# A change to a kernel

A Trainium2 kernel in raw Bass. Each change is traced through the code before it is run; then its result is given, and at the end why.

## The kernel

This version passes the check below. Parts that the changes do not touch are left out, as marked.

~~~python
import numpy as np
import concourse.bass as bass
from concourse import mybir
from contextlib import ExitStack
fp32 = mybir.dt.float32
f32r = mybir.dt.float32r
bf16 = mybir.dt.bfloat16
u16 = mybir.dt.uint16
ALU = mybir.AluOpType
ACT = mybir.ActivationFunctionType
AX = mybir.AxisListType
NB, SC, D = 8, 1601, 512
NEG = -1.0e30
VEC = {"ln_w": 0, "ln_b": 4, "s_q": 8, "s_qx": 12, "s_k": 16, "s_v": 20, "qln_w": 24, "qln_b": 25,
       "kln_w": 26, "kln_b": 27, "qxln_w": 28, "qxln_b": 29, "kxln_w": 30, "kxln_b": 31,
       "smooth": 32, "conv": 64, "norm_w": 320}
NVEC = 321
ROW = {"dt_bias": 0, "a_log": 32, "wq": 64, "wqx": 65, "wk": 66, "wv": 67, "pin": 68, "pw": 69}
NROW = 134
KIND = (0, 0, 0, 0, 1, 1, 1, 1, 2, 2, 3, 3)
TILES = [(128 * i, 128) for i in range(12)] + [(1536, 65)]
SCALE = 1.0 / float(np.sqrt(128.0))
class Steps:
    def __init__(self, sem):
        self.sem, self.n = sem, 0
# ... lines 26 to 31 left out
        self.sem, self.base = sem, base
    def at(self, n):
        return self.sem, self.base + n
def program(nc, x_in, vec_in, row_in, const_in, wattn_in, wk_in, wv_in, ctxt_in, ctxr_in, ctxn_in, wproj_in,
            wqkv_in, wz_in, wba_in, wout_in, gate_in, moe_in, out):
    top = ExitStack()
    with top:
        def sem(name):
            return top.enter_context(nc.semaphore(name))
        def sems(name, n):
            return [sem(f"{name}{i}") for i in range(n)]
        def stack_sb(stack):
            return lambda name, shape, dt=fp32: stack.enter_context(nc.sbuf_tensor(name, shape, dt))
        def dram(name, shape):
            return nc.dram_tensor(name, shape, fp32, kind="Internal").ap()
# ... lines 47 to 52 left out
        sb = stack_sb(top)
# ... lines 54 to 56 left out
        ident, ubd, negm = (cst[:, i, :] for i in range(3))
# ... lines 58 to 65 left out
        ps = top.enter_context(nc.psum_tensor("ps", [128, 4096], fp32))
        def bank(i, n=1):
            return ps[:, 512 * i:512 * (i + n)]
        def three(pe, dst, lh, ll, rh, rl, first, last):
            pe.matmul(dst, lh, rh, start=first, stop=False)
            pe.matmul(dst, lh, rl, start=False, stop=False)
            return pe.matmul(dst, ll, rh, start=False, stop=last)
        dv_step, ac_step, pe_step = sem("dv_step"), sem("ac_step"), sem("pe_step")
        vs, cs, ts = Steps(dv_step), Steps(ac_step), Steps(pe_step)
        d_x, d_vec, d_row, d_cst = sem("d_x"), sem("d_vec"), sem("d_row"), sem("d_cst")
        consts_set = sem("consts_set")
        s12 = ExitStack()
# ... lines 78 to 384 left out
        S = bank(0, 4).rearrange("p (g q t) -> p g q t", g=8, q=4)[:, :, 0:4:3, :]
# ... lines 386 to 491 left out
        kn_ac, kn_dv, k_turned, k_out = sem("kn_ac"), sem("kn_dv"), sem("k_turned"), sem("k_out")
        scored, neg_max, p_exp, p_turned = sem("scored"), sem("neg_max"), sem("p_exp"), sem("p_turned")
        p_high, p_low, pv_done, pc_out = sem("p_high"), sem("p_low"), sem("pv_done"), sem("pc_out")
        pc_turned, pcT_out, xo_done, xo_out = sem("pc_turned"), sem("pcT_out"), sem("xo_done"), sem("xo_out")
        KSET = [(0, 2, 6)[(i + 2) % 3] for i in range(13)]
        def ctxn_load(sp, n):
            b, i = divmod(n, 13)
            o, w = TILES[i]
            if n >= 2:
                sp.wait_ge(cn_low, n - 1)
            if b > 0 and i < 2:
                sp.wait_ge(p_turned, 32 * b)
            sp.dma_start(cnr[0:w, n % 2, :], ctxn_in[b, o:o + w, :]).then_inc(d_cn[n % 2], 16)
        def qb_load(sp, b):
            if b > 0:
                sp.wait_ge(scored, 16 * b)
            sp.dma_start(qb[:, :, :].rearrange("p g (h s) -> p g h s", h=2), qx_d[b]).then_inc(d_qb, 16)
# ... lines 509 to 512 left out
        def s3_sp(sp):
# ... lines 514 to 519 left out
            ctxn_load(sp, 0)
# ... lines 521 to 921 left out
        cat_y, cat_q, pw_high, pw_split, attn_out = sem("cat_y"), sem("cat_q"), sem("pw_high"), sem("pw_split"), sem("attn_out")
        pw_used = sem("pw_used")
# ... lines 924 to 971 left out
        res_var, res_rs, res_norm, res_turned = sem("res_var"), sem("res_rs"), sem("res_norm"), sem("res_turned")
        half_high, half_low = sem("half_high"), sem("half_low")
        def res_first_dv(dv, i, t):
            dv.wait_ge(dv_step, t)
            t = vs(dv.bn_stats(bns[:, i, 0, :], x[:, i, :]))
            dv.wait_ge(dv_step, t)
            t = vs(dv.bn_aggr(mv[:, i, 0, :], bns[:, i, 0, :]))
            dv.wait_ge(dv_step, t)
            dv.tensor_scalar(nv[:, i, 0:1], mv[:, i, 0, 1:2], 1e-5, None, ALU.add).then_inc(res_var, 1)
        def res_second_dv(dv, n, i, xn):
            dv.wait_ge(res_rs, 4 * n + i + 1)
            dv.tensor_scalar(xn[:, i, :], x[:, i, :], mv[:, i, 0, 0:1], rs[:, i, 0:1],
                             ALU.subtract, ALU.mult).then_inc(res_norm, 1)
        def res_po(po, n):
            for i in range(4):
                po.wait_ge(res_var, 4 * n + i + 1)
                po.tensor_tensor(rs[:, i, 0:1], nv[:, i, 0:1], half[:, 0:1], ALU.pow).then_inc(res_rs, 1)
        def res_turn_pe(pe, n, xn):
            for i in range(4):
                if i == 0:
                    pe.wait_ge(res_var, 4 * n + 4)
                pe.wait_ge(res_norm, 4 * n + i + 1)
                for c in range(4):
                    f = pe.transpose(bank(c)[:, 128 * i:128 * i + 128], xn[:, i, 128 * c:128 * c + 128], ident)
                    if i == 3:
                        f.then_inc(res_turned, 1)
        def halves_ac(ac, n, xh):
            for c in range(4):
                ac.wait_ge(res_turned, 4 * n + (4 if c == 0 else c + 1))
                ac.activation(xh[:, c, :], bank(c), ACT.Copy).then_inc(half_high, 1)
        def halves_dv(dv, n, xh, xl):
            for c in range(4):
                dv.wait_ge(half_high, 4 * n + c + 1)
                dv.tensor_tensor(xl[:, c, :], bank(c), xh[:, c, :].bitcast(fp32), ALU.subtract).then_inc(half_low, 1)
# ... lines 1006 to 1039 left out
        wba = sb5("wba", [128, 4, 64])
# ... lines 1041 to 1058 left out
        wba_high, wba_low, ba_done, baT_out = sem("wba_high"), sem("wba_low"), sem("ba_done"), sem("baT_out")
        ba_turned, gate_exp, gate_add, gate_sp, g_sum = sem("ba_turned"), sem("gate_exp"), sem("gate_add"), sem("gate_sp"), sem("g_sum")
        g_done, ngc_out = sem("g_done"), sem("ngc_out")
        qkv_high, qkv_split, qkv_done = sem("qkv_high"), sem("qkv_split"), sem("qkv_done")
        tap0, conv_out, silu_out, cv_turned = sem("tap0"), sem("conv_out"), sem("silu_out"), sem("cv_turned")
        sq_out, sq_sum, vb_out = sem("sq_out"), sem("sq_sum"), sem("vb_out")
# ... lines 1065 to 1401 left out
        def s6_po(po):
            for step, i, k in delta_order():
                if step == "build":
                    n = 8 * i + k
                    g, b = gb[:, n % 3, 0, :, :], gb[:, n % 3, 1, :, :]
                    po.wait_ge(d_gb[n % 3], 16 * (n // 3 + 1))
                    po.tensor_tensor(g, g, negm.unsqueeze(1).to_broadcast([128, 4, 128]), ALU.add).then_inc(g_masked.sem, 1)
                    po.wait_ge(*kqs_out.at(n + 1))
                    po.tensor_tensor(pair(b), pair(b), kq_of(n, 0), ALU.mult).then_inc(b_scaled.sem, 1)
# ... lines 1411 to 1507 left out
        zr = sb7("zr", [128, 4, 512])
# ... lines 1509 to 1525 left out
        rms_out, gate_done, sz_out = Again(wk_high, 4), Again(wk_low, 4), Again(kx_done, 104)
# ... lines 1527 to 1637 left out
        def s7_dv(dv):
# ... lines 1639 to 1662 left out
            for i in range(4):
# ... lines 1664 to 1666 left out
                if i > 0:
                    res_second_dv(dv, 1, i - 1, zr)
            res_second_dv(dv, 1, 3, zr)
        s8 = ExitStack()
        sb8 = stack_sb(s8)
        yh = sb8("yh", [128, 4, 512], f32r)
        yl = sb8("yl", [128, 4, 512], f32r)
        gw = sb8("gw", [128, 4, 8])
        lgT = sb8("lgT", [128, 512])
        gwh = sb8("gwh", [128, 4, 8], f32r)
        gwl = sb8("gwl", [128, 4, 8], f32r)
        pb = sb8("pb", [128, 4, 8])
        m8 = sb8("m8", [128, 4])
        s8m = sb8("s8m", [128, 4])
        cnt = sb8("cnt", [128, 4, 8])
        later = sb8("later", [128, 8, 8])
        cmp0 = sb8("cmp0", [128, 4, 8, 8])
        cmp1 = sb8("cmp1", [128, 4, 8, 8])
        wf = sb8("wf", [128, 4, 8])
        mr = sb8("mr", [128, 3, 1536])
        mh = sb8("mh", [128, 3, 1536], f32r)
        ml = sb8("ml", [128, 3, 1536], f32r)
        sl = sb8("sl", [128, 2, 512])
        hh = sb8("hh", [128, 2, 512], f32r)
        hl = sb8("hl", [128, 2, 512], f32r)
        s8.close()
        d_gw, d_later, d_out, d_mr = sem("d_gw"), sem("d_later"), sem("d_out"), sems("d_mr", 3)
        mo_high, mo_low, up_done = Again(k_turned, 208), Again(k_out, 208), Again(scored, 128)
        h_silu, h_mul, h_high = Again(neg_max, 64), Again(p_exp, 64), Again(p_turned, 256)
        h_low, down_done, y_done = Again(p_high, 256), Again(p_low, 256), Again(pv_done, 64)
        y_acc, gw_high, gw_low = Again(pc_out, 64), Again(pc_turned, 64), Again(pcT_out, 64)
        lg_done, lgT_out, lg_turned = Again(xo_done, 64), Again(xo_out, 64), Again(cat_y, 8)
        lg_sub, lg_exp = Again(cat_q, 8), Again(pw_high, 8)
        def down_wait(eng, n):
            if n % 8 == 7:
                eng.wait_ge(*y_done.at(4 * (n // 8 + 1)))
            else:
                eng.wait_ge(*down_done.at(n + 1 - n // 8))
        def moe_load(sp, n):
            if n >= 3:
                sp.wait_ge(*mo_low.at(n - 2))
            sp.dma_start(mr[:, n % 3, :], moe_in[n]).then_inc(d_mr[n % 3], 16)
        def s8_sp(sp):
            sp.wait_ge(res_turned, 8)
            sp.dma_start(gw[:, :, :], gate_in).then_inc(d_gw, 16)
            sp.dma_start(later[:, :, :], row_in[:, 70:134].rearrange("p (j k) -> p j k", j=8)).then_inc(d_later, 16)
            for n in range(64):
                moe_load(sp, n)
            sp.wait_ge(*y_acc.at(32))
            sp.dma_start(out.rearrange("(t p) d -> p t d", p=128), x[:, :, :]).then_inc(d_out, 16)
            sp.wait_ge(d_out, 16)
        def split_moe_ac(ac, n):
            ac.wait_ge(d_mr[n % 3], 16 * (n // 3 + 1))
            if n >= 3:
                down_wait(ac, n - 3)
            ac.activation(mh[:, n % 3, :], mr[:, n % 3, :], ACT.Copy).then_inc(mo_high.sem, 1)
        def split_moe_dv(dv, n):
            dv.wait_ge(*mo_high.at(n + 1))
            dv.tensor_tensor(ml[:, n % 3, :], mr[:, n % 3, :], mh[:, n % 3, :].bitcast(fp32), ALU.subtract).then_inc(mo_low.sem, 1)
        def up_pe(pe, n):
            s = n % 2
            pe.wait_ge(*mo_low.at(n + 1))
            if n >= 2:
                pe.wait_ge(*h_mul.at(n - 1))
            for a in range(2):
                for c in range(4):
                    if n == 0 and a == 0:
                        pe.wait_ge(half_low, 8 if c == 0 else 4 + c + 1)
                    o = 512 * a + 128 * c
                    f = three(pe, bank(2 * s + a), mh[:, n % 3, o:o + 128], ml[:, n % 3, o:o + 128], yh[:, c, :], yl[:, c, :],
                              c == 0, c == 3)
            f.then_inc(up_done.sem, 1)
        def s8_pe(pe):
            up_pe(pe, 0)
            for n in range(64):
                s, ex, f8 = n % 2, n // 8, n % 8
                if n + 1 < 64:
                    up_pe(pe, n + 1)
                if n == 0:
                    pe.wait_ge(*gw_low.at(1))
                    for c in range(4):
                        f = three(pe, bank(4)[0:8, :], gwh[:, c, :], gwl[:, c, :], yh[:, c, :], yl[:, c, :], c == 0, c == 3)
                    f.then_inc(lg_done.sem, 1)
                    pe.wait_ge(*lgT_out.at(1))
                    for i in range(4):
                        f = pe.transpose(bank(5)[:, 8 * i:8 * i + 8], lgT[0:8, 128 * i:128 * i + 128], ident[0:8, 0:8])
                    f.then_inc(lg_turned.sem, 1)
                    pe.wait_ge(*lg_sub.at(1))
                pe.wait_ge(*h_low.at(n + 1))
                for i in range(4):
                    if f8 == 0 and n > 0:
                        pe.wait_ge(*y_acc.at(4 * (ex - 1) + i + 1))
                    f = three(pe, bank(4 + i), hh[:, s, 128 * i:128 * i + 128], hl[:, s, 128 * i:128 * i + 128],
                              mh[:, n % 3, 1024:1536], ml[:, n % 3, 1024:1536], f8 == 0, f8 == 7)
                    if f8 == 7:
                        f.then_inc(y_done.sem, 1)
                    elif i == 3:
                        f.then_inc(down_done.sem, 1)
        def up_ac(ac, n):
            s = n % 2
            ac.wait_ge(*up_done.at(n + 1))
            if n >= 2:
                ac.wait_ge(*h_low.at(n - 1))
            ac.activation(sl[:, s, :], bank(2 * s), ACT.Silu).then_inc(h_silu.sem, 1)
            ac.wait_ge(*h_mul.at(n + 1))
            if n >= 2:
                down_wait(ac, n - 2)
            ac.activation(hh[:, s, :], sl[:, s, :], ACT.Copy).then_inc(h_high.sem, 1)
        def up_dv(dv, n):
            s = n % 2
            dv.wait_ge(*h_silu.at(n + 1))
            dv.tensor_tensor(sl[:, s, :], bank(2 * s + 1), sl[:, s, :], ALU.mult).then_inc(h_mul.sem, 1)
            dv.wait_ge(*h_high.at(n + 1))
            dv.tensor_tensor(hl[:, s, :], sl[:, s, :], hh[:, s, :].bitcast(fp32), ALU.subtract).then_inc(h_low.sem, 1)
        def s8_ac(ac):
            halves_ac(ac, 1, yh)
            split_moe_ac(ac, 0)
            up_ac(ac, 0)
            split_moe_ac(ac, 1)
            for n in range(64):
                if n + 2 < 64:
                    split_moe_ac(ac, n + 2)
                if n + 1 < 64:
                    up_ac(ac, n + 1)
                if n == 0:
                    ac.wait_ge(d_gw, 16)
                    ac.activation(gwh[:, :, :], gw[:, :, :], ACT.Copy).then_inc(gw_high.sem, 1)
                    ac.wait_ge(*lg_done.at(1))
                    ac.activation(lgT[0:8, :], bank(4)[0:8, :], ACT.Copy).then_inc(lgT_out.sem, 1)
                    ac.wait_ge(*lg_sub.at(1))
                    ac.activation(pb[:, :, :], pb[:, :, :], ACT.Exp).then_inc(lg_exp.sem, 1)
        def over8(a):
            return a.unsqueeze(2).to_broadcast([128, 4, 8])
        def route_dv(dv):
            dv.wait_ge(*gw_high.at(1))
            dv.tensor_tensor(gwl[:, :, :], gw[:, :, :], gwh[:, :, :].bitcast(fp32), ALU.subtract).then_inc(gw_low.sem, 1)
            lg = bank(5)[:, 0:32].rearrange("p (i k) -> p i k", i=4)
            dv.wait_ge(*lg_turned.at(1))
            t = vs(dv.tensor_reduce(m8[:, :], lg, AX.X, ALU.max))
            dv.wait_ge(dv_step, t)
            dv.tensor_tensor(pb[:, :, :], lg, over8(m8[:, :]), ALU.subtract).then_inc(lg_sub.sem, 1)
            dv.wait_ge(*lg_exp.at(1))
            t = vs(dv.tensor_reduce(s8m[:, :], pb[:, :, :], AX.X, ALU.add))
            dv.wait_ge(dv_step, t)
            t = vs(dv.reciprocal(s8m[:, :], s8m[:, :]))
            dv.wait_ge(dv_step, t)
            t = vs(dv.tensor_tensor(pb[:, :, :], pb[:, :, :], over8(s8m[:, :]), ALU.mult))
            dv.wait_ge(dv_step, t)
            dv.wait_ge(d_later, 16)
            for i in range(4):
                mine = pb[:, i, :].unsqueeze(2).to_broadcast([128, 8, 8])
                other = pb[:, i, :].unsqueeze(1).to_broadcast([128, 8, 8])
                vs(dv.tensor_tensor(cmp0[:, i, :, :], mine, other, ALU.is_lt))
                t = vs(dv.tensor_tensor(cmp1[:, i, :, :], mine, other, ALU.is_equal))
                dv.wait_ge(dv_step, t)
                t = vs(dv.tensor_tensor(cmp1[:, i, :, :], cmp1[:, i, :, :], later[:, :, :], ALU.mult))
                dv.wait_ge(dv_step, t)
                t = vs(dv.tensor_tensor(cmp0[:, i, :, :], cmp0[:, i, :, :], cmp1[:, i, :, :], ALU.add))
            dv.wait_ge(dv_step, t)
            t = vs(dv.tensor_reduce(cnt[:, :, :], cmp0[:, :, :, :], AX.X, ALU.add))
            dv.wait_ge(dv_step, t)
            t = vs(dv.scalar_tensor_tensor(wf[:, :, :], cnt[:, :, :], 1.5, pb[:, :, :], ALU.is_lt, ALU.mult))
            dv.wait_ge(dv_step, t)
            t = vs(dv.tensor_reduce(s8m[:, :], wf[:, :, :], AX.X, ALU.add))
            dv.wait_ge(dv_step, t)
            t = vs(dv.reciprocal(s8m[:, :], s8m[:, :]))
            dv.wait_ge(dv_step, t)
            t = vs(dv.tensor_tensor(wf[:, :, :], wf[:, :, :], over8(s8m[:, :]), ALU.mult))
            dv.wait_ge(dv_step, t)
        def s8_dv(dv):
            halves_dv(dv, 1, yh, yl)
            split_moe_dv(dv, 0)
            up_dv(dv, 0)
            split_moe_dv(dv, 1)
            for n in range(64):
                if n + 2 < 64:
                    split_moe_dv(dv, n + 2)
                if n + 1 < 64:
                    up_dv(dv, n + 1)
                if n == 0:
                    route_dv(dv)
                if n % 8 == 7:
                    ex = n // 8
                    for i in range(4):
                        dv.wait_ge(*y_done.at(4 * ex + i + 1))
                        if ex > 0:
                            dv.wait_ge(*y_acc.at(4 * (ex - 1) + i + 1))
                        dv.scalar_tensor_tensor(x[:, i, :], bank(4 + i), wf[:, i, ex:ex + 1], x[:, i, :],
                                                ALU.mult, ALU.add).then_inc(y_acc.sem, 1)
        block = top.enter_context(nc.Block())
        @block.sync
        def _(sp):
            s1_sp(sp)
            s1b_sp(sp)
            s3_sp(sp)
            s4_sp(sp)
            s5_sp(sp)
            s6_sp(sp)
            s7_sp(sp)
            s8_sp(sp)
        @block.vector
        def _(dv):
            s1_dv(dv)
            s1b_dv(dv)
            s3_dv(dv)
            s4_dv(dv)
            s5_dv(dv)
            s6_dv(dv)
            s7_dv(dv)
            s8_dv(dv)
        @block.scalar
        def _(ac):
            s1_ac(ac)
            s1b_ac(ac)
            s3_ac(ac)
            s4_ac(ac)
            s5_ac(ac)
            s6_ac(ac)
            s7_ac(ac)
            s8_ac(ac)
        @block.gpsimd
        def _(po):
            s1_po(po)
            s3_po(po)
            s4_po(po)
            res_po(po, 0)
            s5_po(po)
            s6_po(po)
            s7_po(po)
            res_po(po, 1)
        @block.tensor
        def _(pe):
            s1_pe(pe)
            s1b_pe(pe)
            s3_pe(pe)
            s4_pe(pe)
            res_turn_pe(pe, 0, xn4)
            s5_pe(pe)
            s6_pe(pe)
            s7_pe(pe)
            res_turn_pe(pe, 1, zr)
            s8_pe(pe)
_ORDER = ["x", "vec", "row", "const", "wattn", "wk", "wv", "ctxt", "ctxr", "ctxn", "wproj",
          "wqkv", "wz", "wba", "wout", "gate", "moe"]
def layout(inputs):
    a = {k: np.asarray(v) for k, v in inputs.items()}
    X = {k[9:]: v for k, v in a.items() if k.startswith("L0_xattn_")}
    A = {k[8:]: v for k, v in a.items() if k.startswith("L0_attn_")}
    M = {k[7:]: v for k, v in a.items() if k.startswith("L0_ffn_")}
# ... lines 1916 to 1934 left out
    up = [M[n].reshape(8, 8, 128, 4, 128).transpose(0, 1, 4, 3, 2).reshape(64, 128, 512) for n in ("w1", "w3")]
    down = M["w2"].reshape(8, 512, 8, 128).transpose(0, 2, 3, 1).reshape(64, 128, 512)
    return {
# ... lines 1938 to 1945 left out
        "moe": np.concatenate(up + [down], axis=2),
    }
def kernel(**inputs):
# ... lines 1949 to 1953 left out
    for name in _ORDER:
        v = np.ascontiguousarray(laid[name])
        arrays["in_" + name] = v
        args.append(nc.dram_tensor("in_" + name, v.shape, mybir.dt.from_np(v.dtype), kind="ExternalInput").ap())
    args.append(nc.dram_tensor("out_0", (512, 512), fp32, kind="ExternalOutput").ap())
# ... lines 1959 to 1962 left out
~~~

## The check

Each version is built for the chip and then run in the instruction-level simulator with its race detector on. The run must end, and the outputs must be finite and agree with the reference within bounds. A version can fail by a data race, a semaphore race, a deadlock, NaN or inf, wrong values, a read of memory that it has not written, or a refusal by the build. The simulator fills memory that was never written with NaN and refuses most reads of bytes that still belong to an earlier tile.

## Change 1, to the kernel above

~~~diff
--- before.py
+++ after.py
@@ -18,6 +18,8 @@
 ROW = {"dt_bias": 0, "a_log": 32, "wq": 64, "wqx": 65, "wk": 66, "wv": 67, "pin": 68, "pw": 69}
 NROW = 134
 KIND = (0, 0, 0, 0, 1, 1, 1, 1, 2, 2, 3, 3)
+NBLK = 15
+ROWW = 521
 TILES = [(128 * i, 128) for i in range(12)] + [(1536, 65)]
 SCALE = 1.0 / float(np.sqrt(128.0))
 class Steps:
@@ -33,7 +35,7 @@
     def at(self, n):
         return self.sem, self.base + n
 def program(nc, x_in, vec_in, row_in, const_in, wattn_in, wk_in, wv_in, ctxt_in, ctxr_in, ctxn_in, wproj_in,
-            wqkv_in, wz_in, wba_in, wout_in, gate_in, moe_in, out):
+            wqkv_in, wz_in, wba_in, wout_in, gate_in, route_in, spare_in, moe_in, out):
     top = ExitStack()
     with top:
         def sem(name):
@@ -50,6 +52,7 @@
         gb_d = dram("gb_d", [2, 128, 128])
         at_d = dram("at_d", [4, 32, 2, 2, 32, 32])
         z_d = dram("z_d", [4, 32, 2, 2, 32, 32])
+        xs_d = dram("xs_d", [NBLK * 128, ROWW])
         sb = stack_sb(top)
         vec = sb("vec", [128, 65])
         row = sb("row", [128, 70])
@@ -74,6 +77,7 @@
         vs, cs, ts = Steps(dv_step), Steps(ac_step), Steps(pe_step)
         d_x, d_vec, d_row, d_cst = sem("d_x"), sem("d_vec"), sem("d_row"), sem("d_cst")
         consts_set = sem("consts_set")
+        d_x0 = sem("d_x0")
         s12 = ExitStack()
         sb12 = stack_sb(s12)
         wvf = sb12("wvf", [128, 4096])
@@ -517,6 +521,10 @@
             sp.wait_ge(d_co[1], 64)
             for n in range(4):
                 sp.wait_ge(d_qx[n], 64)
+            for k in range(4):
+                rows = min(512, 128 * NBLK - 512 * k)
+                sp.dma_start(xs_d[512 * k:512 * k + rows, 0:512], x_in[0:rows, :]).then_inc(d_x0, 16)
+            sp.dma_start(xs_d[:, 512:ROWW], spare_in).then_inc(d_x0, 16)
             ctxn_load(sp, 0)
             ctxn_load(sp, 1)
             qb_load(sp, 0)
@@ -1664,137 +1672,278 @@
                 dv.wait_ge(*out_done.at(29 + i))
                 t = vs(dv.tensor_tensor(x[:, i, :], bank(i), x[:, i, :], ALU.add))
                 res_first_dv(dv, i, t)
-                if i > 0:
-                    res_second_dv(dv, 1, i - 1, zr)
-            res_second_dv(dv, 1, 3, zr)
+                if i == 0:
+                    dv.wait_ge(*gate_done.at(32))
+                else:
+                    res_second_dv(dv, 1, i - 1, xn)
+            res_second_dv(dv, 1, 3, xn)
+        RAW = 5
         s8 = ExitStack()
         sb8 = stack_sb(s8)
-        yh = sb8("yh", [128, 4, 512], f32r)
-        yl = sb8("yl", [128, 4, 512], f32r)
+        xn8 = sb8("xn8", [128, 4, ROWW])
+        xn = xn8[:, :, 0:512]
+        mr = sb8("mr", [128, RAW, 2048])
+        mh = sb8("mh", [128, 6, 2048], f32r)
+        ml = sb8("ml", [128, 6, 2048], f32r)
+        yh, yl = (z[:, 5, :].rearrange("p (c t) -> p c t", c=4) for z in (mh, ml))
+        xs = sb8("xs", [128, 2, ROWW])
+        xTh = sb8("xTh", [128, 2, 4, 128], f32r)
+        xTl = sb8("xTl", [128, 2, 4, 128], f32r)
+        sl = sb8("sl", [128, 2, 512])
+        hh = sb8("hh", [128, 2, 4, 128], f32r)
+        hl = sb8("hl", [128, 2, 4, 128], f32r)
+        yo = sb8("yo", [128, 2, 512])
+        rt = sb8("rt", [128, 272 + NBLK])
         gw = sb8("gw", [128, 4, 8])
         lgT = sb8("lgT", [128, 512])
         gwh = sb8("gwh", [128, 4, 8], f32r)
         gwl = sb8("gwl", [128, 4, 8], f32r)
         pb = sb8("pb", [128, 4, 8])
         m8 = sb8("m8", [128, 4])
-        s8m = sb8("s8m", [128, 4])
         cnt = sb8("cnt", [128, 4, 8])
         later = sb8("later", [128, 8, 8])
         cmp0 = sb8("cmp0", [128, 4, 8, 8])
         cmp1 = sb8("cmp1", [128, 4, 8, 8])
+        sel = sb8("sel", [128, 4, 8])
+        sel2 = sb8("sel2", [128, 4, 2, 8])
+        nblk = sb8("nblk", [128, 8])
+        base = sb8("base", [128, 8])
+        slot = sb8("slot", [128, 4, 8])
+        pick = sb8("pick", [128, 4, 2, 8])
+        posf = sb8("posf", [128, 4, 2])
+        posi = sb8("posi", [128, 4, 2], mybir.dt.int32)
+        cmpj = sb8("cmpj", [128, NBLK, 8])
+        ebf = sb8("ebf", [128, NBLK])
+        ebi = sb8("ebi", [128, NBLK], mybir.dt.int32)
         wf = sb8("wf", [128, 4, 8])
-        mr = sb8("mr", [128, 3, 1536])
-        mh = sb8("mh", [128, 3, 1536], f32r)
-        ml = sb8("ml", [128, 3, 1536], f32r)
-        sl = sb8("sl", [128, 2, 512])
-        hh = sb8("hh", [128, 2, 512], f32r)
-        hl = sb8("hl", [128, 2, 512], f32r)
+        wsum = sb8("wsum", [128, 4])
+        before = sb8("before", [128, 4, 8])
+        total = sb8("total", [128, 8])
+        mine8 = sb8("mine8", [128, NBLK, 8])
+        wmul = sb8("wmul", [128, 2, 8])
+        wrow = sb8("wrow", [128, NBLK])
+        token = sb8("token", [128, NBLK], mybir.dt.int32)
+        warm = sb8("warm", [128, 8])
         s8.close()
-        d_gw, d_later, d_out, d_mr = sem("d_gw"), sem("d_later"), sem("d_out"), sems("d_mr", 3)
-        mo_high, mo_low, up_done = Again(k_turned, 208), Again(k_out, 208), Again(scored, 128)
-        h_silu, h_mul, h_high = Again(neg_max, 64), Again(p_exp, 64), Again(p_turned, 256)
-        h_low, down_done, y_done = Again(p_high, 256), Again(p_low, 256), Again(pv_done, 64)
-        y_acc, gw_high, gw_low = Again(pc_out, 64), Again(pc_turned, 64), Again(pcT_out, 64)
-        lg_done, lgT_out, lg_turned = Again(xo_done, 64), Again(xo_out, 64), Again(cat_y, 8)
-        lg_sub, lg_exp = Again(cat_q, 8), Again(pw_high, 8)
-        def down_wait(eng, n):
-            if n % 8 == 7:
-                eng.wait_ge(*y_done.at(4 * (n // 8 + 1)))
+        d_gw, d_later, d_rt, d_out = sem("d_gw"), sem("d_later"), sem("d_rt"), sem("d_out")
+        d_mr, d_xs, d_sorted, d_acc = sems("d_mr", RAW), sems("d_xs", 2), sem("d_sorted"), sem("d_acc")
+        gw_high, gw_low, lg_done = Again(pc_turned, 64), Again(pcT_out, 64), Again(xo_done, 64)
+        lgT_out, lg_turned, lg_sub, lg_exp = Again(xo_out, 64), Again(cat_y, 8), Again(cat_q, 8), Again(pw_high, 8)
+        sel_out, ranked, pos_out, eb_out = Again(pw_split, 8), Again(attn_out, 4), Again(pw_used, 7), Again(wba_high, 1)
+        mo_high, up_low, down_low = Again(k_turned, 208), Again(k_out, 208), Again(scored, 128)
+        up1_done, up3_done, down_done = Again(neg_max, 64), Again(p_exp, 64), Again(qkv_done, 64)
+        h_silu, h_mul, h_turned = Again(p_turned, 256), Again(p_high, 256), Again(p_low, 256)
+        h_high, h_low, y_out = Again(pv_done, 64), Again(pc_out, 64), Again(qkv_split, 64)
+        xs_turned, xT_high, xT_low, row_kept = Again(tap0, 64), Again(conv_out, 64), Again(silu_out, 64), Again(cv_turned, 64)
+        tagged = Again(sq_out, 32)
+        NU = 2 * NBLK
+        CHUNKS = [c for u in range(NU + 2) for c in ((u, 0), (u, 1), (u - 2, 2)) if 0 <= c[0] < NU]
+        SLOT = {c: q for q, c in enumerate(CHUNKS)}
+        def chunk_consumed(eng, q):
+            u, k = CHUNKS[q]
+            eng.wait_ge(*(up1_done, up3_done, down_done)[k].at(u + 1))
+        def chunk_low(eng, q):
+            u, k = CHUNKS[q]
+            if k == 2:
+                eng.wait_ge(*down_low.at(u + 1))
             else:
-                eng.wait_ge(*down_done.at(n + 1 - n // 8))
-        def moe_load(sp, n):
-            if n >= 3:
-                sp.wait_ge(*mo_low.at(n - 2))
-            sp.dma_start(mr[:, n % 3, :], moe_in[n]).then_inc(d_mr[n % 3], 16)
+                eng.wait_ge(*up_low.at(2 * u + k + 1))
+        def xs_load(sp, j):
+            if j == 0:
+                sp.wait_ge(d_sorted, 128)
+            if j >= 2:
+                sp.wait_ge(*xs_turned.at(j - 1))
+                sp.wait_ge(*row_kept.at(j - 1))
+            sp.dma_start(xs[:, j % 2, :], xs_d[128 * j:128 * j + 128, :]).then_inc(d_xs[j % 2], 16)
         def s8_sp(sp):
             sp.wait_ge(res_turned, 8)
+            sp.dma_start(out.rearrange("(t p) d -> p t d", p=128), x[:, :, :]).then_inc(d_out, 16)
             sp.dma_start(gw[:, :, :], gate_in).then_inc(d_gw, 16)
             sp.dma_start(later[:, :, :], row_in[:, 70:134].rearrange("p (j k) -> p j k", j=8)).then_inc(d_later, 16)
-            for n in range(64):
-                moe_load(sp, n)
-            sp.wait_ge(*y_acc.at(32))
-            sp.dma_start(out.rearrange("(t p) d -> p t d", p=128), x[:, :, :]).then_inc(d_out, 16)
+            sp.dma_start(rt[:, :], route_in).then_inc(d_rt, 16)
+            sp.wait_ge(*eb_out.at(1))
+            expert = {}
+            for q, (u, k) in enumerate(CHUNKS):
+                j = u // 2
+                if j not in expert:
+                    expert[j] = sp.value_load(ebi[0:1, j:j + 1], min_val=0, max_val=7)
+                if q == RAW:
+                    xs_load(sp, 0)
+                    xs_load(sp, 1)
+                if k == 0 and u % 2 == 0 and u >= 2 and u // 2 + 1 < NBLK:
+                    xs_load(sp, u // 2 + 1)
+                if q >= RAW:
+                    chunk_low(sp, q - RAW)
+                sp.dma_start(mr[:, q % RAW, :], moe_in[bass.ds(expert[j] * 6 + (3 * (u % 2) + k), 1), :, :].rearrange("a p n -> (a p) n")
+                             ).then_inc(d_mr[q % RAW], 16)
             sp.wait_ge(d_out, 16)
-        def split_moe_ac(ac, n):
-            ac.wait_ge(d_mr[n % 3], 16 * (n // 3 + 1))
-            if n >= 3:
-                down_wait(ac, n - 3)
-            ac.activation(mh[:, n % 3, :], mr[:, n % 3, :], ACT.Copy).then_inc(mo_high.sem, 1)
-        def split_moe_dv(dv, n):
-            dv.wait_ge(*mo_high.at(n + 1))
-            dv.tensor_tensor(ml[:, n % 3, :], mr[:, n % 3, :], mh[:, n % 3, :].bitcast(fp32), ALU.subtract).then_inc(mo_low.sem, 1)
-        def up_pe(pe, n):
-            s = n % 2
-            pe.wait_ge(*mo_low.at(n + 1))
-            if n >= 2:
-                pe.wait_ge(*h_mul.at(n - 1))
-            for a in range(2):
-                for c in range(4):
-                    if n == 0 and a == 0:
-                        pe.wait_ge(half_low, 8 if c == 0 else 4 + c + 1)
-                    o = 512 * a + 128 * c
-                    f = three(pe, bank(2 * s + a), mh[:, n % 3, o:o + 128], ml[:, n % 3, o:o + 128], yh[:, c, :], yl[:, c, :],
-                              c == 0, c == 3)
-            f.then_inc(up_done.sem, 1)
+            sp.wait_ge(d_acc, 16 * NBLK)
+        def row_add(po, j):
+            po.wait_ge(*y_out.at(j + 1))
+            po.wait_ge(*row_kept.at(j + 1))
+            if j == 0:
+                po.wait_ge(d_out, 16)
+            else:
+                po.wait_ge(d_acc, 16 * j)
+            po.indirect_dma_start(out, bass.IndirectOffsetOnAxis(ap=token[:, j:j + 1], axis=0), yo[:, j % 2, :], None,
+                                  bounds_check=511, oob_is_err=False, compute_op=ALU.add).then_inc(d_acc, 16)
+        def s8_po(po):
+            po.wait_ge(*pos_out.at(1))
+            po.wait_ge(*tagged.at(2))
+            po.wait_ge(res_norm, 8)
+            po.wait_ge(d_x0, 80)
+            for i in range(4):
+                for k in range(2):
+                    po.indirect_dma_start(xs_d[:, :], bass.IndirectOffsetOnAxis(ap=posi[:, i, k:k + 1], axis=0),
+                                          xn8[:, i, :], None).then_inc(d_sorted, 16)
+            for u in range(NU):
+                q = SLOT[u, 2]
+                po.wait_ge(*mo_high.at(q + 1))
+                po.tensor_tensor(ml[:, q % 6, :], mr[:, q % RAW, :], mh[:, q % 6, :].bitcast(fp32), ALU.subtract).then_inc(down_low.sem, 1)
+                if u % 2 == 1 and u >= 5:
+                    row_add(po, (u - 5) // 2)
+            for j in range((NU - 5) // 2, NBLK):
+                row_add(po, j)
+        def up_pe(pe, u, k):
+            j, s = u // 2, u % 2
+            q = SLOT[u, k]
+            chunk_low(pe, q)
+            if k == 0:
+                pe.wait_ge(*xT_low.at(j + 1))
+            if u >= 2:
+                if k == 0:
+                    pe.wait_ge(*h_silu.at(u - 1))
+                else:
+                    pe.wait_ge(*h_mul.at(u - 1))
+            for c in range(4):
+                f = three(pe, bank(2 * s + k), xTh[:, j % 2, c, :], xTl[:, j % 2, c, :],
+                          mh[:, q % 6, 512 * c:512 * c + 512], ml[:, q % 6, 512 * c:512 * c + 512], c == 0, c == 3)
+            f.then_inc((up1_done, up3_done)[k].sem, 1)
+        def h_turn_pe(pe, u):
+            pe.wait_ge(*h_mul.at(u + 1))
+            if u >= 2:
+                pe.wait_ge(*h_low.at(u - 1))
+            for c in range(4):
+                f = pe.transpose(bank(4 + u % 2)[:, 128 * c:128 * c + 128], sl[:, u % 2, 128 * c:128 * c + 128], ident)
+            f.then_inc(h_turned.sem, 1)
+        def xs_turn_pe(pe, j):
+            pe.wait_ge(d_xs[j % 2], 16 * (j // 2 + 1))
+            if j > 0:
+                pe.wait_ge(*xT_low.at(j))
+            for c in range(4):
+                f = pe.transpose(bank(7)[:, 128 * c:128 * c + 128], xs[:, j % 2, 128 * c:128 * c + 128], ident)
+            f.then_inc(xs_turned.sem, 1)
+        def down_pe(pe, u):
+            j, s = u // 2, u % 2
+            q = SLOT[u, 2]
+            chunk_low(pe, q)
+            pe.wait_ge(*h_low.at(u + 1))
+            if s == 0 and j > 0:
+                pe.wait_ge(*y_out.at(j))
+            for c in range(4):
+                f = three(pe, bank(6), hh[:, s, c, :], hl[:, s, c, :], mh[:, q % 6, 512 * c:512 * c + 512],
+                          ml[:, q % 6, 512 * c:512 * c + 512], s == 0 and c == 0, s == 1 and c == 3)
+            f.then_inc(down_done.sem, 1)
         def s8_pe(pe):
-            up_pe(pe, 0)
-            for n in range(64):
-                s, ex, f8 = n % 2, n // 8, n % 8
-                if n + 1 < 64:
-                    up_pe(pe, n + 1)
-                if n == 0:
-                    pe.wait_ge(*gw_low.at(1))
-                    for c in range(4):
-                        f = three(pe, bank(4)[0:8, :], gwh[:, c, :], gwl[:, c, :], yh[:, c, :], yl[:, c, :], c == 0, c == 3)
-                    f.then_inc(lg_done.sem, 1)
-                    pe.wait_ge(*lgT_out.at(1))
-                    for i in range(4):
-                        f = pe.transpose(bank(5)[:, 8 * i:8 * i + 8], lgT[0:8, 128 * i:128 * i + 128], ident[0:8, 0:8])
-                    f.then_inc(lg_turned.sem, 1)
-                    pe.wait_ge(*lg_sub.at(1))
-                pe.wait_ge(*h_low.at(n + 1))
-                for i in range(4):
-                    if f8 == 0 and n > 0:
-                        pe.wait_ge(*y_acc.at(4 * (ex - 1) + i + 1))
-                    f = three(pe, bank(4 + i), hh[:, s, 128 * i:128 * i + 128], hl[:, s, 128 * i:128 * i + 128],
-                              mh[:, n % 3, 1024:1536], ml[:, n % 3, 1024:1536], f8 == 0, f8 == 7)
-                    if f8 == 7:
-                        f.then_inc(y_done.sem, 1)
-                    elif i == 3:
-                        f.then_inc(down_done.sem, 1)
-        def up_ac(ac, n):
-            s = n % 2
-            ac.wait_ge(*up_done.at(n + 1))
-            if n >= 2:
-                ac.wait_ge(*h_low.at(n - 1))
-            ac.activation(sl[:, s, :], bank(2 * s), ACT.Silu).then_inc(h_silu.sem, 1)
-            ac.wait_ge(*h_mul.at(n + 1))
-            if n >= 2:
-                down_wait(ac, n - 2)
-            ac.activation(hh[:, s, :], sl[:, s, :], ACT.Copy).then_inc(h_high.sem, 1)
-        def up_dv(dv, n):
-            s = n % 2
-            dv.wait_ge(*h_silu.at(n + 1))
-            dv.tensor_tensor(sl[:, s, :], bank(2 * s + 1), sl[:, s, :], ALU.mult).then_inc(h_mul.sem, 1)
-            dv.wait_ge(*h_high.at(n + 1))
-            dv.tensor_tensor(hl[:, s, :], sl[:, s, :], hh[:, s, :].bitcast(fp32), ALU.subtract).then_inc(h_low.sem, 1)
+            pe.wait_ge(*gw_low.at(1))
+            for c in range(4):
+                pe.wait_ge(half_low, 4 + c + 1)
+                f = three(pe, bank(4)[0:8, :], gwh[:, c, :], gwl[:, c, :], yh[:, c, :], yl[:, c, :], c == 0, c == 3)
+            f.then_inc(lg_done.sem, 1)
+            pe.wait_ge(*lgT_out.at(1))
+            for i in range(4):
+                f = pe.transpose(bank(5)[:, 8 * i:8 * i + 8], lgT[0:8, 128 * i:128 * i + 128], ident[0:8, 0:8])
+            f.then_inc(lg_turned.sem, 1)
+            pe.wait_ge(*sel_out.at(1))
+            pe.wait_ge(d_rt, 16)
+            pe.matmul(bank(5)[:, 64:96], rt[:, 0:128], sel[:, :, :].rearrange("p i k -> p (i k)"), start=True, stop=False)
+            pe.matmul(bank(5)[:, 64:96], rt[:, 128:256], before[:, :, :].rearrange("p i k -> p (i k)"), start=False, stop=True)
+            pe.matmul(bank(5)[:, 96:104], rt[:, 128:256], total[:, :], start=True, stop=True).then_inc(ranked.sem, 1)
+            xs_turn_pe(pe, 0)
+            for u in range(NU + 2):
+                if u < NU:
+                    up_pe(pe, u, 0)
+                if 1 <= u <= NU:
+                    h_turn_pe(pe, u - 1)
+                if u % 2 == 0 and u // 2 + 1 < NBLK:
+                    xs_turn_pe(pe, u // 2 + 1)
+                if u < NU:
+                    up_pe(pe, u, 1)
+                if u >= 2:
+                    down_pe(pe, u - 2)
+        def chunk_high_ac(ac, q):
+            ac.wait_ge(d_mr[q % RAW], 16 * (q // RAW + 1))
+            if q == 5:
+                ac.wait_ge(*lg_done.at(1))
+            if q >= 6:
+                chunk_consumed(ac, q - 6)
+            ac.activation(mh[:, q % 6, :], mr[:, q % RAW, :], ACT.Copy).then_inc(mo_high.sem, 1)
+        def h_silu_ac(ac, u):
+            ac.wait_ge(*up1_done.at(u + 1))
+            if u >= 2:
+                ac.wait_ge(*h_turned.at(u - 1))
+            ac.activation(sl[:, u % 2, :], bank(2 * (u % 2)), ACT.Silu).then_inc(h_silu.sem, 1)
+        def h_high_ac(ac, u):
+            ac.wait_ge(*h_turned.at(u + 1))
+            if u >= 2:
+                ac.wait_ge(*down_done.at(u - 1))
+            ac.activation(hh[:, u % 2, :, :].rearrange("p c t -> p (c t)"), bank(4 + u % 2), ACT.Copy).then_inc(h_high.sem, 1)
+        def xT_high_ac(ac, j):
+            ac.wait_ge(*xs_turned.at(j + 1))
+            if j >= 2:
+                ac.wait_ge(*up3_done.at(2 * j - 2))
+            ac.activation(xTh[:, j % 2, :, :].rearrange("p c t -> p (c t)"), bank(7), ACT.Copy).then_inc(xT_high.sem, 1)
         def s8_ac(ac):
             halves_ac(ac, 1, yh)
-            split_moe_ac(ac, 0)
-            up_ac(ac, 0)
-            split_moe_ac(ac, 1)
-            for n in range(64):
-                if n + 2 < 64:
-                    split_moe_ac(ac, n + 2)
-                if n + 1 < 64:
-                    up_ac(ac, n + 1)
-                if n == 0:
-                    ac.wait_ge(d_gw, 16)
-                    ac.activation(gwh[:, :, :], gw[:, :, :], ACT.Copy).then_inc(gw_high.sem, 1)
-                    ac.wait_ge(*lg_done.at(1))
-                    ac.activation(lgT[0:8, :], bank(4)[0:8, :], ACT.Copy).then_inc(lgT_out.sem, 1)
-                    ac.wait_ge(*lg_sub.at(1))
-                    ac.activation(pb[:, :, :], pb[:, :, :], ACT.Exp).then_inc(lg_exp.sem, 1)
+            ac.wait_ge(d_gw, 16)
+            ac.activation(gwh[:, :, :], gw[:, :, :], ACT.Copy).then_inc(gw_high.sem, 1)
+            ac.activation(warm[:, :], gw[:, 0, :], ACT.Exp)
+            ac.wait_ge(*lg_done.at(1))
+            ac.activation(lgT[0:8, :], bank(4)[0:8, :], ACT.Copy).then_inc(lgT_out.sem, 1)
+            ac.wait_ge(*lg_sub.at(1))
+            ac.activation(pb[:, :, :], pb[:, :, :], ACT.Exp).then_inc(lg_exp.sem, 1)
+            ac.activation(warm[:, :], gw[:, 0, :], ACT.Silu)
+            for q in range(2):
+                chunk_high_ac(ac, q)
+            xT_high_ac(ac, 0)
+            for u in range(NU + 1):
+                if u < NU:
+                    h_silu_ac(ac, u)
+                if u >= 1:
+                    h_high_ac(ac, u - 1)
+                if u % 2 == 0 and u // 2 + 1 < NBLK:
+                    xT_high_ac(ac, u // 2 + 1)
+                for q in range(3 * u + 2, 3 * u + 5):
+                    if q < 3 * NU:
+                        chunk_high_ac(ac, q)
+        def chunk_low_dv(dv, q):
+            if q >= 0 and q < 3 * NU and CHUNKS[q][1] < 2:
+                dv.wait_ge(*mo_high.at(q + 1))
+                dv.tensor_tensor(ml[:, q % 6, :], mr[:, q % RAW, :], mh[:, q % 6, :].bitcast(fp32), ALU.subtract).then_inc(up_low.sem, 1)
+        def h_low_dv(dv, u):
+            dv.wait_ge(*h_high.at(u + 1))
+            dv.tensor_tensor(hl[:, u % 2, :, :].rearrange("p c t -> p (c t)"), bank(4 + u % 2),
+                             hh[:, u % 2, :, :].rearrange("p c t -> p (c t)").bitcast(fp32), ALU.subtract).then_inc(h_low.sem, 1)
+        def h_mul_dv(dv, u):
+            dv.wait_ge(*h_silu.at(u + 1))
+            dv.wait_ge(*up3_done.at(u + 1))
+            dv.tensor_tensor(sl[:, u % 2, :], bank(2 * (u % 2) + 1), sl[:, u % 2, :], ALU.mult).then_inc(h_mul.sem, 1)
+        def xT_low_dv(dv, j):
+            dv.wait_ge(*xT_high.at(j + 1))
+            dv.tensor_tensor(xTl[:, j % 2, :, :].rearrange("p c t -> p (c t)"), bank(7),
+                             xTh[:, j % 2, :, :].rearrange("p c t -> p (c t)").bitcast(fp32), ALU.subtract).then_inc(xT_low.sem, 1)
+        def row_keep_dv(dv, j):
+            dv.wait_ge(d_xs[j % 2], 16 * (j // 2 + 1))
+            vs(dv.tensor_copy(token[:, j:j + 1], xs[:, j % 2, 520:521].bitcast(mybir.dt.int32)))
+            t = vs(dv.tensor_tensor(wmul[:, j % 2, :], xs[:, j % 2, 512:520], mine8[:, j, :], ALU.mult))
+            dv.wait_ge(dv_step, t)
+            dv.tensor_reduce(wrow[:, j:j + 1], wmul[:, j % 2, :], AX.X, ALU.add).then_inc(row_kept.sem, 1)
+        def y_out_dv(dv, j):
+            dv.wait_ge(*row_kept.at(j + 1))
+            dv.wait_ge(*down_done.at(2 * j + 2))
+            if j >= 2:
+                dv.wait_ge(d_acc, 16 * (j - 1))
+            dv.tensor_scalar(yo[:, j % 2, :], bank(6), wrow[:, j:j + 1], None, ALU.mult).then_inc(y_out.sem, 1)
         def over8(a):
             return a.unsqueeze(2).to_broadcast([128, 4, 8])
         def route_dv(dv):
@@ -1806,53 +1955,98 @@
             dv.wait_ge(dv_step, t)
             dv.tensor_tensor(pb[:, :, :], lg, over8(m8[:, :]), ALU.subtract).then_inc(lg_sub.sem, 1)
             dv.wait_ge(*lg_exp.at(1))
-            t = vs(dv.tensor_reduce(s8m[:, :], pb[:, :, :], AX.X, ALU.add))
-            dv.wait_ge(dv_step, t)
-            t = vs(dv.reciprocal(s8m[:, :], s8m[:, :]))
-            dv.wait_ge(dv_step, t)
-            t = vs(dv.tensor_tensor(pb[:, :, :], pb[:, :, :], over8(s8m[:, :]), ALU.mult))
+            t = vs(dv.tensor_reduce(wsum[:, :], pb[:, :, :], AX.X, ALU.add))
+            dv.wait_ge(dv_step, t)
+            t = vs(dv.reciprocal(wsum[:, :], wsum[:, :]))
+            dv.wait_ge(dv_step, t)
+            t = vs(dv.tensor_tensor(pb[:, :, :], pb[:, :, :], over8(wsum[:, :]), ALU.mult))
             dv.wait_ge(dv_step, t)
             dv.wait_ge(d_later, 16)
             for i in range(4):
                 mine = pb[:, i, :].unsqueeze(2).to_broadcast([128, 8, 8])
                 other = pb[:, i, :].unsqueeze(1).to_broadcast([128, 8, 8])
                 vs(dv.tensor_tensor(cmp0[:, i, :, :], mine, other, ALU.is_lt))
-                t = vs(dv.tensor_tensor(cmp1[:, i, :, :], mine, other, ALU.is_equal))
-                dv.wait_ge(dv_step, t)
+                t_equal = vs(dv.tensor_tensor(cmp1[:, i, :, :], mine, other, ALU.is_equal))
+            for i in range(4):
+                dv.wait_ge(dv_step, t_equal)
                 t = vs(dv.tensor_tensor(cmp1[:, i, :, :], cmp1[:, i, :, :], later[:, :, :], ALU.mult))
-                dv.wait_ge(dv_step, t)
-                t = vs(dv.tensor_tensor(cmp0[:, i, :, :], cmp0[:, i, :, :], cmp1[:, i, :, :], ALU.add))
+            dv.wait_ge(dv_step, t)
+            t = vs(dv.tensor_tensor(cmp0[:, :, :, :], cmp0[:, :, :, :], cmp1[:, :, :, :], ALU.add))
             dv.wait_ge(dv_step, t)
             t = vs(dv.tensor_reduce(cnt[:, :, :], cmp0[:, :, :, :], AX.X, ALU.add))
             dv.wait_ge(dv_step, t)
-            t = vs(dv.scalar_tensor_tensor(wf[:, :, :], cnt[:, :, :], 1.5, pb[:, :, :], ALU.is_lt, ALU.mult))
-            dv.wait_ge(dv_step, t)
-            t = vs(dv.tensor_reduce(s8m[:, :], wf[:, :, :], AX.X, ALU.add))
-            dv.wait_ge(dv_step, t)
-            t = vs(dv.reciprocal(s8m[:, :], s8m[:, :]))
-            dv.wait_ge(dv_step, t)
-            t = vs(dv.tensor_tensor(wf[:, :, :], wf[:, :, :], over8(s8m[:, :]), ALU.mult))
-            dv.wait_ge(dv_step, t)
+            t = vs(dv.tensor_scalar(sel[:, :, :], cnt[:, :, :], 1.5, None, ALU.is_lt))
+            t_none = vs(dv.memset(before[:, 0, :], 0.0))
+            for i in range(4):
+                dv.wait_ge(dv_step, t_none if i == 0 else t)
+                nxt = before[:, i + 1, :] if i < 3 else total[:, :]
+                f = dv.tensor_tensor(nxt, before[:, i, :], sel[:, i, :], ALU.add)
+                if i < 3:
+                    t = vs(f)
+            f.then_inc(sel_out.sem, 1)
+            for k in range(2):
+                vs(dv.tensor_scalar(sel2[:, :, k, :], cnt[:, :, :], float(k), None, ALU.is_equal))
+            t = vs(dv.tensor_tensor(wf[:, :, :], pb[:, :, :], sel[:, :, :], ALU.mult))
+            dv.wait_ge(dv_step, t)
+            t = vs(dv.tensor_reduce(wsum[:, :], wf[:, :, :], AX.X, ALU.add))
+            dv.wait_ge(dv_step, t)
+            t = vs(dv.reciprocal(wsum[:, :], wsum[:, :]))
+            dv.wait_ge(d_rt, 16)
+            dv.tensor_copy(xn8[:, :, 520].bitcast(mybir.dt.int32), rt[:, 260:264]).then_inc(tagged.sem, 1)
+            dv.wait_ge(dv_step, t)
+            dv.tensor_tensor(xn8[:, :, 512:520], wf[:, :, :], over8(wsum[:, :]), ALU.mult).then_inc(tagged.sem, 1)
+            dv.wait_ge(*ranked.at(1))
+            rank = bank(5)[:, 64:96].rearrange("p (i k) -> p i k", i=4)
+            t = vs(dv.tensor_tensor(cmp0[:, 0, :, 0:4], bank(5)[:, 96:104].unsqueeze(2).to_broadcast([128, 8, 4]),
+                                    rt[:, 256:260].unsqueeze(1).to_broadcast([128, 8, 4]), ALU.is_gt))
+            dv.wait_ge(dv_step, t)
+            t = vs(dv.tensor_reduce(nblk[:, :], cmp0[:, 0, :, 0:4], AX.X, ALU.add))
+            dv.wait_ge(dv_step, t)
+            t = vs(dv.tensor_tensor(cmp1[:, 0, :, :], nblk[:, :].unsqueeze(1).to_broadcast([128, 8, 8]), later[:, :, :], ALU.mult))
+            dv.wait_ge(dv_step, t)
+            t = vs(dv.tensor_reduce(base[:, :], cmp1[:, 0, :, :], AX.X, ALU.add))
+            dv.wait_ge(dv_step, t)
+            t = vs(dv.scalar_tensor_tensor(slot[:, :, :], base[:, :].unsqueeze(1).to_broadcast([128, 4, 8]), 128.0, rank,
+                                           ALU.mult, ALU.add))
+            t_end = vs(dv.tensor_tensor(nblk[:, :], base[:, :], nblk[:, :], ALU.add))
+            dv.wait_ge(dv_step, t)
+            t = vs(dv.tensor_tensor(pick[:, :, :, :], slot[:, :, :].unsqueeze(2).to_broadcast([128, 4, 2, 8]),
+                                    sel2[:, :, :, :], ALU.mult))
+            dv.wait_ge(dv_step, t)
+            t = vs(dv.tensor_reduce(posf[:, :, :], pick[:, :, :, :], AX.X, ALU.add))
+            dv.wait_ge(dv_step, t)
+            dv.tensor_copy(posi[:, :, :], posf[:, :, :]).then_inc(pos_out.sem, 1)
+            dv.wait_ge(dv_step, t_end)
+            t = vs(dv.tensor_tensor(cmpj[:, :, :], nblk[:, :].unsqueeze(1).to_broadcast([128, NBLK, 8]),
+                                    rt[:, 272:272 + NBLK].unsqueeze(2).to_broadcast([128, NBLK, 8]), ALU.is_le))
+            dv.wait_ge(dv_step, t)
+            t = vs(dv.tensor_reduce(ebf[:, :], cmpj[:, :, :], AX.X, ALU.add))
+            dv.wait_ge(dv_step, t)
+            dv.tensor_scalar(ebi[:, :], ebf[:, :], 7.0, None, ALU.min).then_inc(eb_out.sem, 1)
+            return vs(dv.tensor_tensor(mine8[:, :, :], ebf[:, :].unsqueeze(2).to_broadcast([128, NBLK, 8]),
+                                       rt[:, 264:272].unsqueeze(1).to_broadcast([128, NBLK, 8]), ALU.is_equal))
         def s8_dv(dv):
             halves_dv(dv, 1, yh, yl)
-            split_moe_dv(dv, 0)
-            up_dv(dv, 0)
-            split_moe_dv(dv, 1)
-            for n in range(64):
-                if n + 2 < 64:
-                    split_moe_dv(dv, n + 2)
-                if n + 1 < 64:
-                    up_dv(dv, n + 1)
-                if n == 0:
-                    route_dv(dv)
-                if n % 8 == 7:
-                    ex = n // 8
-                    for i in range(4):
-                        dv.wait_ge(*y_done.at(4 * ex + i + 1))
-                        if ex > 0:
-                            dv.wait_ge(*y_acc.at(4 * (ex - 1) + i + 1))
-                        dv.scalar_tensor_tensor(x[:, i, :], bank(4 + i), wf[:, i, ex:ex + 1], x[:, i, :],
-                                                ALU.mult, ALU.add).then_inc(y_acc.sem, 1)
+            t_mine = route_dv(dv)
+            for q in range(2):
+                chunk_low_dv(dv, q)
+            dv.wait_ge(dv_step, t_mine)
+            xT_low_dv(dv, 0)
+            row_keep_dv(dv, 0)
+            for u in range(NU + 2):
+                if u % 2 == 0 and u >= 4:
+                    y_out_dv(dv, u // 2 - 2)
+                if 1 <= u <= NU:
+                    h_low_dv(dv, u - 1)
+                if u % 2 == 0 and u // 2 + 1 < NBLK:
+                    xT_low_dv(dv, u // 2 + 1)
+                    row_keep_dv(dv, u // 2 + 1)
+                chunk_low_dv(dv, 3 * u + 2)
+                if u < NU:
+                    h_mul_dv(dv, u)
+                chunk_low_dv(dv, 3 * u + 3)
+                chunk_low_dv(dv, 3 * u + 4)
+            y_out_dv(dv, NBLK - 1)
         block = top.enter_context(nc.Block())
         @block.sync
         def _(sp):
@@ -1894,6 +2088,7 @@
             s6_po(po)
             s7_po(po)
             res_po(po, 1)
+            s8_po(po)
         @block.tensor
         def _(pe):
             s1_pe(pe)
@@ -1904,10 +2099,10 @@
             s5_pe(pe)
             s6_pe(pe)
             s7_pe(pe)
-            res_turn_pe(pe, 1, zr)
+            res_turn_pe(pe, 1, xn)
             s8_pe(pe)
 _ORDER = ["x", "vec", "row", "const", "wattn", "wk", "wv", "ctxt", "ctxr", "ctxn", "wproj",
-          "wqkv", "wz", "wba", "wout", "gate", "moe"]
+          "wqkv", "wz", "wba", "wout", "gate", "route", "spare", "moe"]
 def layout(inputs):
     a = {k: np.asarray(v) for k, v in inputs.items()}
     X = {k[9:]: v for k, v in a.items() if k.startswith("L0_xattn_")}
@@ -1932,8 +2127,13 @@
     ctx = a["ctx_2048"]
     ctxt = ctx[:, :1536].reshape(8, 12, 128, 4, 128).transpose(0, 1, 4, 3, 2)
     ctxr = ctx[:, 1536:].reshape(8, 65, 4, 128).transpose(0, 3, 2, 1)
-    up = [M[n].reshape(8, 8, 128, 4, 128).transpose(0, 1, 4, 3, 2).reshape(64, 128, 512) for n in ("w1", "w3")]
-    down = M["w2"].reshape(8, 512, 8, 128).transpose(0, 2, 3, 1).reshape(64, 128, 512)
+    up = [M[n].reshape(8, 2, 512, 4, 128).transpose(0, 1, 4, 3, 2) for n in ("w1", "w3")]
+    down = M["w2"].reshape(8, 512, 2, 4, 128).transpose(0, 2, 4, 3, 1)
+    route = np.concatenate([(k < i), np.ones((128, 128)), np.tile(128.0 * np.arange(4), (128, 1)),
+                            np.arange(512).reshape(4, 128).T, np.tile(np.arange(8), (128, 1)),
+                            np.tile(np.arange(NBLK), (128, 1))], axis=1).astype(np.float32)
+    spare = np.concatenate([np.zeros((128 * NBLK, 8), np.float32),
+                            np.full((128 * NBLK, 1), 1 << 20, np.int32).view(np.float32)], axis=1)
     return {
         "x": a["x"].reshape(512, 512), "vec": vec, "row": row, "const": const, "wattn": wattn,
         "wk": kvt[0], "wv": kvt[1], "ctxt": ctxt, "ctxr": ctxr, "ctxn": ctx,
@@ -1943,7 +2143,8 @@
         "wba": np.concatenate([A["w_b"], A["w_a"]], axis=1).reshape(4, 128, 64).transpose(1, 0, 2),
         "wout": A["w_out"].reshape(32, 128, 512),
         "gate": M["gate_w"].T.reshape(4, 128, 8).transpose(1, 0, 2),
-        "moe": np.concatenate(up + [down], axis=2),
+        "route": route, "spare": spare,
+        "moe": np.stack(up + [down], axis=2).reshape(48, 128, 2048),
     }
 def kernel(**inputs):
     import concourse.bacc as bacc
~~~

### Trace

1. The hunks in order.
 - Constants `NBLK = 15` and `ROWW = 521`; new arguments `route_in` and `spare_in`.
 - DRAM `xs_d` [1920, 521] and semaphore `d_x0`. `s3_sp` gains five fill DMAs into `xs_d`.
 - `s7_dv` writes `xn` (a slice of `xn8`) instead of `zr` and gains a wait on `gate_done.at(32)`.
 - Stage 8 buffers are replaced: `mr` has RAW = 5 slots of 2048, `mh`/`ml` have 6, and `yh`/`yl` are slot 5 of these. `xs`, `xTh`, `xTl`, `yo`, `rt` and many of the routing tiles are new.
 - Semaphores: `d_rt`, five `d_mr`, two `d_xs`, `d_sorted`, `d_acc`, and new `Again` bases.
 - `CHUNKS`/`SLOT` order the weight chunks. `xs_load` is new, and `s8_sp` is rewritten with `value_load` and dynamic reads of `moe_in`.
 - `s8_po` is new, with scatters, down-chunk lows and accumulating scatters into `out`.
 - PE, ACT and DVE bodies are rewritten: banks 0-3 for up, 4-5 for turned h, 6 for down, 7 for turned x. `route_dv` now sorts tokens.
 - `layout` adds `route` and `spare` and restacks `moe` to [48, 128, 2048].

2. Fill of `xs_d`. For k = 0..2 `rows` is 512. For k = 3 it is min(512, 1920 - 1536) = 384. `spare_in` fills columns 512:521 with eight zero weights and the tag 1 << 20. Five DMAs give 80, and `po.wait_ge(d_x0, 80)` asks for exactly that before the scatters. Every byte of `xs_d` is therefore written before `xs_load` reads it.

3. Space. `xn8` 8336, `mr` 40960, `mh` and `ml` 49152 each, `xs` 4168, `xTh`/`xTl` 8192, `sl` 4096, `hh`/`hl` 8192, `yo` 4096, and the remaining tiles below 9000: about 185000 bytes. The resident tiles `x` (8192), the constants, `row` and `vec` add little over 10 KB in the printed lines. The Trainium skill's SBUF page gives about 208 KiB, so the printed part leaves more than 5 KiB. Some resident declarations are left out.

4. Is NBLK large enough? There are 512 tokens with two experts each, 1024 entries over eight experts. The largest sum of ceilings is 15. `nblk` counts the thresholds 0, 128, 256, 384 below a count, which is that ceiling. Unused blocks get `ebf` = 8, so `mine8` is zero there and `ebi` is clipped to 7. This closes.

5. Routing on DVE. `before[:, 0]` is memset and the first trip waits `t_none`, which also covers `sel`. Trips 1 to 3 wait for the previous add, and the last result goes to `total` with `sel_out`. PE waits `sel_out` and `d_rt` before the three matmuls into bank 5. The third start on columns 96:104 clears bits, not the data at 64:96, as the Trainium skill's PSUM page states. DVE has already read `lg` by then, ordered through `lg_sub` and `sel_out`. The left-out part of `layout` defines k and i.

6. Weight layout. `w1` becomes (e, half, p, c, h) and `w2` becomes (e, half, p, c, d). The stack on axis 2 gives index 6e + 3·half + k, which equals `expert[j] * 6 + (3 * (u % 2) + k)`. Matches.

7. Chunk order, run by hand from `for u in range(NU + 2) for c in ((u, 0), (u, 1), (u - 2, 2)) if 0 <= c[0] < NU`. u = 0 gives q0 = (0,0) and q1 = (0,1), since (-2,2) is filtered. u = 1 gives q2 = (1,0) and q3 = (1,1). u = 2 gives q4 = (2,0), q5 = (2,1), q6 = (0,2). A middle trip u = 10 gives q28, q29 and q30 = (8,2). The last are q88 = (28,2) and q89 = (29,2). The total is 90, equal to 3·NU.

8. `s8_sp` against that order. q0..q3 load `mr` slots 0..3; none is at least RAW and none has u ≥ 2. At q4, (u, k) = (2, 0): is `q == RAW` true? RAW is 5, so no, and `xs_load(sp, 0)` and `xs_load(sp, 1)` have not been issued. Is `if k == 0 and u % 2 == 0 and u >= 2 and u // 2 + 1 < NBLK` true? k = 0, u = 2, and 2 < 15, so yes: `xs_load(sp, 2)` is called at q4.

9. Inside `xs_load(sp, 2)`, j = 2 skips the `d_sorted` wait and executes `sp.wait_ge(*xs_turned.at(j - 1))`, that is base + 1, then `row_kept.at(1)`. Who raises them? `xs_turned` is raised only by `xs_turn_pe`, whose first call has j = 0 and waits `pe.wait_ge(d_xs[0], 16)`. `row_kept` is raised by `row_keep_dv(dv, 0)`, which also waits `d_xs[0]` at 16. `d_xs[0]` is raised only by the DMA inside `xs_load` with even j. The first such DMA is that of the j = 2 load itself, behind this wait, and the j = 0 load is placed at q5, after this wait in SP's own program.

10. Could another path satisfy the wait? `xs_turned = Again(tap0, 64)` starts from the finished count of `tap0`; its earlier use is left out, and base 64 is taken as that final count. No other engine issues `xs_load`, and SP cannot step past its own wait. SP therefore stops at q4, PE stops at `xs_turn_pe(pe, 0)`, DVE at `xT_low_dv(dv, 0)` and ACT at `xT_high_ac(ac, 0)`. The cycle holds on every schedule.

11. The remaining places, briefly. Slot reuse of `mr` waits `chunk_low(sp, q - RAW)`, and each low waits its high, so both readers are done. `mh` slot 5 waits `lg_done` before `yh` is overwritten; the `ml` side follows through `mo_high`. Bank 6 waits `y_out.at(j)` before its next start. The accumulating scatters are serialized by `d_acc`, and the first waits `d_out`. The early `xn` writes over stage 7 memory are guarded by `gate_done.at(32)`; the layout of that memory is left out. None of these is an earlier certain failure in the printed lines.

12. Forecast: the certain fault is SP waiting at q4 for the turn of `xs` block 0, whose load stands after that wait in the same queue. Everything up to routing should run, after which the engines should wait on one another for ever. A race or a wrong value in the left-out parts is only possible; the hang is certain.

Verdict before the run: it deadlocks (chance of passing: 3 in 100).

### Result

The version deadlocked.

~~~text
DeadlockException: Deadlock detected!
simulate(): machine quiescent with 36 timeline(s) still parked — deadlock:
  core 0 I-1362: parked on SemWait { wait: SyncWait { sync_type: semaphore, id: 220, ant_name: Some("tap0"), wait_mode: sem_ge_imm, wait_value: Some(65), wait_reg: None }, receive_overhead_ns: 0 }
  core 0 I-14585: parked on SemWait { wait: SyncWait { sync_type: semaphore, id: 220, ant_name: Some("tap0"), wait_mode: sem_ge_imm, wait_value: Some(65), wait_reg: None }, receive_overhead_ns: 8 }
  core 0 I-15750: parked on SemWait { wait: SyncWait { sync_type: semaphore, id: 165, ant_name: Some("k_turned"), wait_mode: sem_ge_imm, wait_value: Some(215), wait_reg: None }, receive_overhead_ns: 35 }
[cut]
~~~

## Trying a fix

Steps 8 to 10 found this fault. The value 65 on `tap0` is base 64 plus `j - 1` for `xs_load(sp, 2)`; the cut lines name no engine. `k_turned` at 215 fits Pool's wait for high chunk 6. Blocks 0 and 1 must be loaded first.

~~~diff
--- before.py
+++ after.py
@@ -1768,5 +1768,5 @@
                 if j not in expert:
                     expert[j] = sp.value_load(ebi[0:1, j:j + 1], min_val=0, max_val=7)
-                if q == RAW:
+                if q == RAW - 1:
                     xs_load(sp, 0)
                     xs_load(sp, 1)
~~~

At q4 SP now issues blocks 0 and 1, then block 2, whose waits need only block 0's turn and row. Chunks 0 and 1 are already loaded, so PE, ACT and DVE can reach them, and `d_sorted` needs only the scatters. Recounted later trips show no cycle through the five raw and six split slots. No count or tile grows. A hidden race over reused memory, a wrong base or a wrong value beyond routing remains possible. Chance of passing: 87 in 100.

The patched version failed with a data race.

~~~text
RaceCondition: Single-core race (core 0)
READ(out_0) without proper synchronization with prior op WRITE(out_0) that updates d_acc to 208, but this READ only waited on d_acc >= 192. Both are SDMA packets (numbered per (queue, engine) ring, over the whole run, in the order their producers registered them): prior is packet #20 on SWDGE queue 0 (qPoolDynamic) engine 0; current is packet #21 on SWDGE queue 0 (qPoolDynamic) engine 0: same ring (engine 0), but no packet from #20 up to (not including) #21 carries DMB, and a bit on the later packet itself orders nothing before it. Remedy: DMB on the earlier packet (or one between them) if the [cut]
[cut]
~~~

### A second try, on top of the first

The first try's cause was right: the deadlock is gone, and the run now reaches the additions into `out`, where a hidden fault shows. `row_add(po, j)` waits for `16 * j` on `d_acc` and raises it to `16 * (j + 1)`, so the write at 208 and the wait for 192 both belong to j = 12. The `u` loop in `s8_po` calls `row_add(po, (u - 5) // 2)` for odd u from 5 to 29, so j runs from 0 to 12. The tail added by the change starts at `(NU - 5) // 2`, again 12, so block 12 is added twice, the second time beside the first addition. A longer wait would still count its rows twice. The tail must start at 13. On DVE, `y_out_dv` covers 0 to 13, then 14, with no repeat.

~~~diff
--- before.py
+++ after.py
@@ -1803,5 +1803,5 @@
                 if u % 2 == 1 and u >= 5:
                     row_add(po, (u - 5) // 2)
-            for j in range((NU - 5) // 2, NBLK):
+            for j in range((NU - 5) // 2 + 1, NBLK):
                 row_add(po, j)
         def up_pe(pe, u, k):
~~~

Pool now adds each of the 15 blocks once. Addition 13 waits for 208 and 14 for 224, and the last brings `d_acc` to 240, exactly what SP awaits. DVE's last wait on `d_acc`, for 208 before block 14, is met by block 12's one addition. No buffer, semaphore or other order changes. The remaining risk is a wrong value or a late race that the run had not yet reached. Chance of passing: 91 in 100.

The patched version passed the check.

The pass confirms both cures together for the simulator; the patched version was not run on a chip. The first run tested the `RAW - 1` hunk alone: it removed the deadlock and then met the repeated addition. The tail hunk passed only with the first in place. The patch cures both faults: it moves two loads one chunk earlier and drops one surplus `row_add`. It gives up no part of the change, and the printed lines show no third place to mend.

## Why change 1 failed

The deciding rule comes from the code: one engine's program must not wait for something whose cause it issues only later. A chip would hang too, since no other engine issues these loads. Before the change, `moe_load(sp, n)` waited only for `mo_low` of load n - 3, already issued on SP.

The second rule comes from the DMA order. Within one ring a later packet's read is not ordered after an earlier packet's write, and across engines nothing is ordered. An accumulate reads its destination and writes it later, so one that may touch the same bytes as an earlier one must be ordered after that one's completion, for which a wait for its full count serves. The second call with the same j repeats the first call's wait, which does not cover the first call's completion. On overlap an addition may be lost; without overlap the block counts twice. Before the change no such pair existed: DVE added each expert once into `x`, behind `y_acc`, and one DMA wrote `out`.

The trace in hindsight. The forecast of a deadlock was right. Steps 7 to 10 decided it, by listing q4 = (2, 0) and following `xs_load(sp, 2)`. Step 10 took base 64 from left-out lines; the message's 65 agrees.

Step 11 is false in "The accumulating scatters are serialized by `d_acc`". That does not hold between the two calls for block 12, and the first try's run reported that race. Step 12 named a race or a wrong value as possible only for the left-out parts; that is not false, but it passed over this fault, which is in printed lines. In the patched version the tail covers 13 and 14 alone.

To carry over. When loads are placed by conditions on a chunk index, list the first trips and check that no load's wait depends on a load that the same queue issues later. Where a tail loop finishes work begun in a main loop, compute both index ranges and check that they neither overlap nor leave a gap.
